# A change to a kernel

A Trainium2 kernel in Tile for eight cores. Each change is traced through the code before it is run; then its result is given, and at the end why.

## The inputs

From the reference program:

~~~python
kernel_name = 'mk_macaron_d2_jaxref_r4_cdb059'
~~~

The reference program's inputs, by name, type and shape, before any split over the cores:

~~~text
L0_attn_emb: bfloat16 [8, 512, 256]
L0_attn_W1: bfloat16 [256, 256]
L0_attn_W2: bfloat16 [256, 256]
L0_attn_W3: bfloat16 [256, 256]
L0_attn_Wo: bfloat16 [256, 256]
L0_ffn_gate_w: bfloat16 [2, 256]
L0_ffn_w1: bfloat16 [2, 256, 1024]
L0_ffn_b1: bfloat16 [2, 1024]
L0_ffn_w2: bfloat16 [2, 1024, 256]
L0_ffn_b2: bfloat16 [2, 256]
L0_ffn_sw1: bfloat16 [256, 1024]
L0_ffn_sb1: bfloat16 [1024]
L0_ffn_sw2: bfloat16 [1024, 256]
L0_ffn_sb2: bfloat16 [256]
L1_attn_Wq: bfloat16 [256, 1024]
L1_attn_Wk: bfloat16 [256, 256]
L1_attn_Wv: bfloat16 [256, 256]
L1_attn_Wo: bfloat16 [1024, 256]
L1_ffn_w_gate: bfloat16 [704, 256]
L1_ffn_w_up: bfloat16 [704, 256]
L1_ffn_w_down: bfloat16 [256, 704]
~~~

## The kernel

This version passes the check below.

~~~python
import math
import numpy as np
import ml_dtypes
import concourse.bass as bass
import concourse.tile as tile
from concourse import mybir
BF = mybir.dt.bfloat16
F32 = mybir.dt.float32
U16 = mybir.dt.uint16
U32 = mybir.dt.uint32
ALU = mybir.AluOpType
ACTF = mybir.ActivationFunctionType
AX = mybir.AxisListType
ALL = ("core_a", "core_b", "hbm")
def input_shard_spec():
    return {
        "L0_attn_emb": (ALL, None, None),
        "L1_ffn_w_down": (ALL, None),
    }
def _consts():
    ident = np.eye(128, dtype=np.float32)
    r0 = np.zeros((128, 128), np.float32)
    for i in range(0, 128, 2):
        r0[i + 1, i] = -1.0
        r0[i, i + 1] = 1.0
    r1 = np.zeros((128, 128), np.float32)
    for h in range(0, 128, 64):
        for i in range(32):
            r1[h + i + 32, h + i] = -1.0
            r1[h + i, h + i + 32] = 1.0
    mats = np.concatenate([ident, r0, r1], axis=1).astype(ml_dtypes.bfloat16)
    inv0 = (1.0 / 10000.0 ** (np.arange(0, 32, 2, dtype=np.float32) / np.float32(32))).astype(np.float32)
    t0 = (np.arange(64)[None, :] * 8 + np.arange(8)[:, None]).astype(np.float32)
    f0 = np.repeat(inv0, 2)[:, None, None] * t0[None]
    f0 = np.tile(f0.reshape(32, 512), (4, 1)).astype(np.float32)
    inv1 = (1.0 / 10000.0 ** (np.arange(0, 64, 2, dtype=np.float32) / np.float32(64))).astype(np.float32)
    f1 = np.concatenate([inv1, inv1])[:, None] * np.arange(512, dtype=np.float32)[None]
    f1 = np.tile(f1, (2, 1)).astype(np.float32)
    tabs = np.concatenate([np.cos(f0), np.sin(f0), np.cos(f1), np.sin(f1)], axis=1).astype(np.float32)
    return mats, tabs
class K:
    pass
def kernel(tc: tile.TileContext, ins: dict, outs: list) -> None:
    nc = tc.nc
    from contextlib import ExitStack
    with ExitStack() as ctx:
        _build(ctx, tc, nc, ins, outs)
def _build(ctx, tc, nc, ins, outs):
    P = 128
    out = outs[0]
    cst = ctx.enter_context(tc.tile_pool(name="cst", bufs=1))
    wk = ctx.enter_context(tc.tile_pool(name="wk", bufs=2))
    sm = ctx.enter_context(tc.tile_pool(name="sm", bufs=4))
    ps = ctx.enter_context(tc.psum_pool(name="ps", bufs=1))
    def big():
        return ps.tile([P, 2, 512], F32, name="big", tag="big", bufs=2)
    def acc():
        return ps.tile([P, 512], F32, name="acc", tag="acc", bufs=3)
    def trp(cols):
        return ps.tile([P, cols], BF, name="trp", tag="tr", bufs=1)
    mats_np, tabs_np = _consts()
    mats_d = nc.inline_tensor(mats_np, name="c_mats")
    tabs_d = nc.inline_tensor(tabs_np, name="c_tabs")
    pid = nc.sync.partition_id()
    xb16 = cst.tile([P, 4, 256], BF, name="xb16")
    nc.sync.dma_start(xb16[:], ins["L0_attn_emb"][0, :, :].rearrange("(t p) e -> p t e", p=P))
    mats = cst.tile([P, 384], BF, name="mats")
    nc.scalar.dma_start(mats[:], mats_d[:, :])
    ident = mats[:, 0:128]
    gw = cst.tile([P, 2, 256], BF, name="gw")
    nc.scalar.dma_start(gw[:], ins["L0_ffn_gate_w"][:, :].partition_broadcast(P))
    bias_r = cst.tile([24, 128], BF, name="bias_r")
    nc.sync.dma_start(bias_r[0:16, :], ins["L0_ffn_b1"][:, :].rearrange("e (j p) -> (e j) p", p=P))
    nc.sync.dma_start(bias_r[16:24, :], ins["L0_ffn_sb1"][:].rearrange("(j p) -> j p", p=P))
    w1 = []
    w2 = []
    for e in range(3):
        a = cst.tile([P, 2, 1024], BF, name=f"w1_{e}")
        b = cst.tile([P, 8, 256], BF, name=f"w2_{e}")
        src1 = ins["L0_ffn_sw1"][:, :] if e == 2 else ins["L0_ffn_w1"][e, :, :]
        src2 = ins["L0_ffn_sw2"][:, :] if e == 2 else ins["L0_ffn_w2"][e, :, :]
        w1.append((a, src1))
        w2.append((b, src2))
    for e in (2, 0, 1):
        nc.sync.dma_start(w1[e][0][:], w1[e][1].rearrange("(k p) n -> p k n", p=P))
        nc.sync.dma_start(w2[e][0][:], w2[e][1].rearrange("(j p) n -> p j n", p=P))
    w1 = [a for a, _ in w1]
    w2 = [a for a, _ in w2]
    b2b = cst.tile([P, 3, 256], BF, name="b2b")
    nc.scalar.dma_start(b2b[:, 0:2, :], ins["L0_ffn_b2"][:, :].partition_broadcast(P))
    nc.scalar.dma_start(b2b[:, 2, :], ins["L0_ffn_sb2"][:].partition_broadcast(P))
    gu_raw = cst.tile([88, 2, 256], BF, name="gu_raw")
    for i, nm in enumerate(("L1_ffn_w_gate", "L1_ffn_w_up")):
        v = ins[nm][:, :].rearrange("(b j) k -> j b k", j=16)
        for jj in range(2):
            nc.sync.dma_start(
                gu_raw[jj * 44 : (jj + 1) * 44, i, :], v[bass.ds(pid * 2 + jj, 1), :, :].rearrange("o b k -> (o b) k")
            )
    dn_raw = cst.tile([32, 704], BF, name="dn_raw")
    nc.sync.dma_start(dn_raw[:], ins["L1_ffn_w_down"][:, :])
    tabs = cst.tile([P, 4, 512], F32, name="tabs")
    nc.sync.dma_start(tabs[:], tabs_d[:, :].rearrange("p (a f) -> p a f", a=4))
    wa_raw = cst.tile([P, 4, 2, 256], BF, name="wa_raw")
    for i, nm in enumerate(("L0_attn_W1", "L0_attn_W2", "L0_attn_W3", "L0_attn_Wo")):
        nc.sync.dma_start(wa_raw[:, i, :, :], ins[nm][:, :].rearrange("(m p) e -> p m e", p=P))
    wq_raw = cst.tile([P, 2, 1024], BF, name="wq_raw")
    nc.sync.dma_start(wq_raw[:], ins["L1_attn_Wq"][:, :].rearrange("(k p) n -> p k n", p=P))
    wkv = cst.tile([P, 2, 2, 256], BF, name="wkv")
    nc.sync.dma_start(wkv[:, :, 0, :], ins["L1_attn_Wk"][:, :].rearrange("(k p) n -> p k n", p=P))
    nc.sync.dma_start(wkv[:, :, 1, :], ins["L1_attn_Wv"][:, :].rearrange("(k p) n -> p k n", p=P))
    wo1 = cst.tile([P, 8, 256], BF, name="wo1")
    nc.sync.dma_start(wo1[:], ins["L1_attn_Wo"][:, :].rearrange("(c p) n -> p c n", p=P))
    X = [cst.tile([P, 256], F32, name=f"X{t}") for t in range(4)]
    for t in range(4):
        nc.gpsimd.tensor_copy(X[t][:], xb16[:, t, :])
    mhalf = cst.tile([P, 2], F32, name="mhalf")
    nc.gpsimd.memset(mhalf[:], -0.5)
    gd = cst.tile([P, 256], F32, name="gd")
    nc.vector.tensor_sub(gd[:], gw[:, 1, :], gw[:, 0, :])
    bt = trp(32)
    nc.tensor.transpose(bt[:, 0:24], bias_r[:], ident[0:24, 0:24])
    bias = cst.tile([P, 24], F32, name="bias")
    nc.vector.tensor_copy(bias[:], bt[:, 0:24])
    wq = cst.tile([P, 2, 1024], BF, name="wq")
    wo_pm = cst.tile([P, 2, 256], BF, name="wo_pm")
    b2h = cst.tile([P, 256], F32, name="b2h")
    nc.gpsimd.tensor_add(b2h[:], b2b[:, 0, :], b2b[:, 1, :])
    nc.gpsimd.tensor_add(b2h[:], b2h[:], b2b[:, 2, :])
    nc.gpsimd.tensor_scalar(b2h[:], b2h[:], 0.5, None, ALU.mult)
    def ln_stats(t):
        st = sm.tile([P, 6], F32, name="st")
        nc.vector.bn_stats(st[:], X[t][:])
        mv = sm.tile([P, 2], F32, name="mv")
        nc.vector.bn_aggr(mv[:], st[:])
        ve = sm.tile([P, 1], F32, name="ve")
        nc.gpsimd.tensor_scalar(ve[:], mv[:, 1:2], 1e-5, None, ALU.add)
        rs = sm.tile([P, 1], F32, name="rs")
        nc.gpsimd.tensor_tensor(rs[:], ve[:], mhalf[:, 0:1], ALU.pow)
        return mv, rs
    def normed(t, dst, mv, rs):
        nc.vector.tensor_scalar(dst, X[t][:], mv[:, 0:1], rs[:], ALU.subtract, ALU.mult)
    flip = [0]
    def evac(dst, src):
        flip[0] ^= 1
        if flip[0]:
            nc.vector.tensor_copy(dst, src)
        else:
            nc.scalar.copy(dst, src)
    def ffn0(hf):
        xT = wk.tile([P, 3, 2, 256], BF, name="xT")
        xpre = []
        for q in range(2):
            t = 2 * hf + q
            mv, rs = ln_stats(t)
            xn = wk.tile([P, 3, 256], BF, name="xn3")
            normed(t, xn[:, 2, :], mv, rs)
            junk = wk.tile([P, 256], F32, name="junk")
            g = sm.tile([P, 1], F32, name="g")
            nc.vector.scalar_tensor_tensor(
                junk[:], X[t][:], mv[:, 0:1], gd[:], ALU.subtract, ALU.mult, accum_out=g[:]
            )
            m1 = sm.tile([P, 1], F32, name="m1")
            nc.vector.tensor_scalar(m1[:], g[:], 0.0, None, ALU.is_gt)
            nc.vector.tensor_scalar(xn[:, 1, :], xn[:, 2, :], m1[:], None, ALU.mult)
            nc.vector.tensor_sub(xn[:, 0, :], xn[:, 2, :], xn[:, 1, :])
            tp = trp(768)
            for e in (2, 0, 1):
                for k in range(2):
                    nc.tensor.transpose(
                        tp[:, (e * 2 + k) * 128 : (e * 2 + k + 1) * 128], xn[:, e, k * 128 : (k + 1) * 128], ident
                    )
            evac(xT[:, :, :, q * 128 : (q + 1) * 128], tp[:].rearrange("p (e k t) -> p e k t", e=3, k=2))
            xp = wk.tile([P, 256], F32, name="xp", bufs=4)
            nc.gpsimd.tensor_add(xp[:], X[t][:], b2h[:])
            xpre.append(xp)
        yield
        ac = [acc(), acc()]
        todo = []
        def second(item):
            n, e, j, hT = item
            for q in range(2):
                nc.tensor.matmul(
                    ac[q][:, 0:256],
                    lhsT=hT[:, q * 128 : (q + 1) * 128],
                    rhs=w2[e][:, j, :],
                    start=(n == 0),
                    stop=(n == 23),
                )
        n = 0
        for e in (2, 0, 1):
            for jp in range(4):
                hp = big()
                for ji in range(2):
                    j = jp * 2 + ji
                    for k in range(2):
                        nc.tensor.matmul(
                            hp[:, ji, 0:256],
                            lhsT=w1[e][:, k, j * 128 : (j + 1) * 128],
                            rhs=xT[:, e, k, :],
                            start=(k == 0),
                            stop=(k == 1),
                        )
                    hT = wk.tile([P, 256], BF, name="hT", bufs=8)
                    bc = bias[:, e * 8 + j : e * 8 + j + 1]
                    if ji == 0:
                        nc.scalar.activation(hT[:], hp[:, ji, 0:256], ACTF.Relu, bias=bc)
                    else:
                        nc.vector.tensor_scalar(hT[:], hp[:, ji, 0:256], bc, 0.0, ALU.add, ALU.max)
                    todo.append((n, e, j, hT))
                    n += 1
                    if len(todo) > 3:
                        second(todo.pop(0))
                    yield
        while todo:
            second(todo.pop(0))
        for q in range(2):
            t = 2 * hf + q
            nc.vector.scalar_tensor_tensor(X[t][:], ac[q][:, 0:256], 0.5, xpre[q][:], ALU.mult, ALU.add)
        yield
    waT = cst.tile([P, 3, 2, 256], BF, name="waT")
    woT = cst.tile([P, 2, 256], BF, name="woT")
    def attn0_weights():
        for m in range(2):
            nc.gpsimd.tensor_copy(
                wo_pm[:, m, :].rearrange("p (q s) -> p q s", q=8),
                wa_raw[:, 3, m, :].rearrange("p (s q) -> p q s", q=8),
            )
        for k in range(2):
            for cp in range(2):
                nc.gpsimd.tensor_copy(
                    wq[:, k, cp * 512 : (cp + 1) * 512].rearrange("p (g e d) -> p g e d", g=4, e=2),
                    wq_raw[:, k, cp * 512 : (cp + 1) * 512].rearrange("p (e g d) -> p g e d", e=2, g=4),
                )
        for i in range(3):
            tp = trp(512)
            for m in range(2):
                for k in range(2):
                    nc.tensor.transpose(
                        tp[:, k * 256 + m * 128 : k * 256 + (m + 1) * 128],
                        wa_raw[:, i, m, k * 128 : (k + 1) * 128],
                        ident,
                    )
            evac(waT[:, i, :, :], tp[:].rearrange("p (k n) -> p k n", k=2))
        tp = trp(512)
        for m in range(2):
            for kc in range(2):
                nc.tensor.transpose(
                    tp[:, kc * 256 + m * 128 : kc * 256 + (m + 1) * 128],
                    wo_pm[:, m, kc * 128 : (kc + 1) * 128],
                    ident,
                )
        evac(woT[:], tp[:].rearrange("p (k n) -> p k n", k=2))
    o0 = cst.tile([P, 2, 2, 256], BF, name="o0")
    def attn0(hh):
        xT = wk.tile([P, 2, 256], BF, name="xTa")
        for q in range(2):
            t = 2 * hh + q
            mv, rs = ln_stats(t)
            xn = wk.tile([P, 256], BF, name="xn1")
            normed(t, xn[:], mv, rs)
            tp = trp(256)
            for k in range(2):
                nc.tensor.transpose(tp[:, k * 128 : (k + 1) * 128], xn[:, k * 128 : (k + 1) * 128], ident)
            evac(xT[:, :, q * 128 : (q + 1) * 128], tp[:].rearrange("p (k t) -> p k t", k=2))
            yield
        qk = big()
        for w in range(2):
            for pb in range(8):
                for g in range(4):
                    for k in range(2):
                        nc.tensor.matmul(
                            qk[32 * g : 32 * g + 32, w, pb * 64 : (pb + 1) * 64],
                            lhsT=waT[:, w, k, pb * 32 : (pb + 1) * 32],
                            rhs=xT[:, k, g * 64 : (g + 1) * 64],
                            start=(k == 0),
                            stop=(k == 1),
                            tile_position=(0, 32 * g),
                        )
                yield
        A = wk.tile([P, 2, 512], BF, name="A0", tag="A")
        B = wk.tile([P, 2, 512], BF, name="B0", tag="B")
        for w in range(2):
            nc.vector.tensor_mul(A[:, w, :], qk[:, w, :], tabs[:, 0, :])
            nc.vector.tensor_mul(B[:, w, :], qk[:, w, :], tabs[:, 1, :])
        rp = big()
        for w in range(2):
            nc.tensor.matmul(rp[:, w, :], lhsT=ident, rhs=A[:, w, :], start=True, stop=False)
            nc.tensor.matmul(rp[:, w, :], lhsT=mats[:, 128:256], rhs=B[:, w, :], start=False, stop=True)
        qkT = wk.tile([P, 2, 512], BF, name="qkT0")
        nc.scalar.copy(
            qkT[:, 0, :].rearrange("p (u b s) -> p b u s", u=2, b=8), rp[:, 0, :].rearrange("p (b u s) -> p b u s", b=8, u=2)
        )
        nc.vector.tensor_copy(qkT[:, 1, :], rp[:, 1, :])
        yield
        vp = acc()
        for g in range(4):
            for o in range(2):
                for k in range(2):
                    nc.tensor.matmul(
                        vp[64 * o : 64 * o + 64, g * 128 : (g + 1) * 128],
                        lhsT=xT[:, k, g * 64 : (g + 1) * 64],
                        rhs=waT[:, 2, k, :].rearrange("p (kt o d) -> p o kt d", o=2, d=32)[:, o, :, :],
                        start=(k == 0),
                        stop=(k == 1),
                    )
        v0 = wk.tile([P, 4, 4, 33], BF, name="v0")
        nc.gpsimd.memset(v0[:], 1.0)
        nc.vector.tensor_copy(v0[:, :, :, 0:32], vp[:].rearrange("p (g kt d) -> p g kt d", g=4, kt=4))
        yield
        ac = [acc(), acc()]
        for pr in range(2):
            ex = wk.tile([P, 4, 2, 512], BF, name="ex", tag="ex")
            for kt in range(4):
                sp = big()
                for gi in range(2):
                    g = 2 * pr + gi
                    nc.tensor.matmul(
                        sp[:, gi, :],
                        lhsT=qkT[32 * g : 32 * g + 32, 1, kt * 128 : (kt + 1) * 128],
                        rhs=qkT[32 * g : 32 * g + 32, 0, :],
                        start=True,
                        stop=True,
                    )
                nc.scalar.activation(ex[:, kt, :, :], sp[:], ACTF.Exp, scale=1.0 / math.sqrt(8.0))
                yield
            for gi in range(2):
                g = 2 * pr + gi
                for u in range(2):
                    for kc in range(2):
                        for kt in range(4):
                            nc.tensor.matmul(
                                ac[u][:, (kc * 4 + g) * 33 : (kc * 4 + g + 1) * 33],
                                lhsT=ex[:, kt, gi, (u * 2 + kc) * 128 : (u * 2 + kc + 1) * 128],
                                rhs=v0[:, g, kt, :],
                                start=(kt == 0),
                                stop=(kt == 3),
                            )
                yield
        for u in range(2):
            av = ac[u][:, 0:264].rearrange("p (kc g d) -> p kc g d", kc=2, g=4)
            rd = sm.tile([P, 2, 4, 1], F32, name="rd0")
            nc.vector.reciprocal(rd[:], av[:, :, :, 32:33])
            nc.vector.tensor_mul(
                o0[:, u, :, hh * 128 : (hh + 1) * 128].rearrange("p kc (g d) -> p kc g d", g=4),
                av[:, :, :, 0:32],
                rd[:].to_broadcast([P, 2, 4, 32]),
            )
        yield
    def attn0_out():
        for u in range(2):
            for st in range(2):
                t = u * 2 + st
                f = acc()
                for kc in range(2):
                    nc.tensor.matmul(
                        f[:, 0:256],
                        lhsT=woT[:, kc, st * 128 : (st + 1) * 128],
                        rhs=o0[:, u, kc, :],
                        start=(kc == 0),
                        stop=(kc == 1),
                    )
                nc.vector.tensor_add(X[t][:], X[t][:], f[:, 0:256])
    def quant_w(dst, src, rows, nb):
        n = nb * 16
        am = sm.tile([P, 44], F32, name="am_w", bufs=2)
        nc.vector.tensor_reduce(am[0:rows, 0:nb], src, axis=AX.X, op=ALU.max, apply_absolute_value=True)
        sc = sm.tile([P, 44], F32, name="sc_w", bufs=2)
        nc.vector.tensor_scalar(sc[0:rows, 0:nb], am[0:rows, 0:nb], 1.0 / 6.0, 1e-12, ALU.mult, ALU.max)
        iv = sm.tile([P, 44], F32, name="iv_w", bufs=2)
        nc.vector.reciprocal(iv[0:rows, 0:nb], sc[0:rows, 0:nb])
        nc.vector.tensor_scalar(iv[0:rows, 0:nb], iv[0:rows, 0:nb], 1.0 - 2.0**-22, None, ALU.mult)
        v = wk.tile([P, 704], F32, name="v_w", bufs=1)
        C = wk.tile([P, 704], F32, name="C_w", bufs=1)
        vv = v[0:rows, 0:n].rearrange("p (b j) -> p b j", j=16)
        cv = C[0:rows, 0:n].rearrange("p (b j) -> p b j", j=16)
        nc.vector.tensor_mul(vv, src, iv[0:rows, 0:nb].unsqueeze(2).to_broadcast([rows, nb, 16]))
        nc.vector.tensor_scalar(
            C[0:rows, 0:n].bitcast(U32), v[0:rows, 0:n].bitcast(U32), 0x7F800000, 0x00400000, ALU.bitwise_and, ALU.bitwise_or
        )
        nc.vector.tensor_scalar(C[0:rows, 0:n], C[0:rows, 0:n], 2.0**22, 1.5 * 2.0**22, ALU.mult, ALU.max)
        nc.vector.tensor_add(v[0:rows, 0:n], v[0:rows, 0:n], C[0:rows, 0:n])
        nc.vector.tensor_sub(v[0:rows, 0:n], v[0:rows, 0:n], C[0:rows, 0:n])
        nc.vector.tensor_mul(dst, vv, sc[0:rows, 0:nb].unsqueeze(2).to_broadcast([rows, nb, 16]))
    def quant_a(dst, src, nb):
        n = nb * 16
        am = sm.tile([P, 44], F32, name="am")
        nc.vector.tensor_reduce(
            am[:, 0:nb], src.rearrange("p j b -> p b j"), axis=AX.X, op=ALU.max, apply_absolute_value=True
        )
        sc = sm.tile([P, 44], F32, name="sc")
        nc.vector.tensor_scalar(sc[:, 0:nb], am[:, 0:nb], 1.0 / 6.0, 1e-12, ALU.mult, ALU.max)
        s16 = sm.tile([P, 44], BF, name="s16")
        nc.vector.tensor_copy(s16[:, 0:nb], sc[:, 0:nb])
        i16 = sm.tile([P, 44], BF, name="i16")
        with nc.allow_low_precision("bf16 reciprocal of the block scale"):
            nc.vector.reciprocal(i16[:, 0:nb], sc[:, 0:nb])
        v = wk.tile([P, 704], BF, name="v_a")
        C = wk.tile([P, 704], BF, name="C_a")
        r = wk.tile([P, 704], BF, name="r_a")
        def jb(x):
            return x[:, 0:n].rearrange("p (j b) -> p j b", j=16)
        def bc(x):
            return x[:, 0:nb].unsqueeze(1).to_broadcast([P, 16, nb])
        nc.vector.tensor_mul(jb(v), src, bc(i16))
        nc.vector.tensor_scalar(C[:, 0:n].bitcast(U16), v[:, 0:n].bitcast(U16), 0x7F80, 0x0040, ALU.bitwise_and, ALU.bitwise_or)
        nc.vector.tensor_scalar(C[:, 0:n], C[:, 0:n], 64.0, 96.0, ALU.mult, ALU.max)
        nc.vector.tensor_add(r[:, 0:n], v[:, 0:n], C[:, 0:n])
        nc.vector.tensor_sub(r[:, 0:n], r[:, 0:n], C[:, 0:n])
        nc.vector.tensor_mul(dst, jb(r), bc(s16))
    NG = 544
    mine = cst.tile([P, NG], BF, name="mine")
    G = cst.tile([P, 8, NG], BF, name="G")
    def fp4_weights():
        nc.gpsimd.memset(mine[:], 0.0)
        guq = cst.tile([88, 2, 256], BF, name="guq")
        for i in range(2):
            quant_w(
                guq[:, i, :].rearrange("p (j b) -> p b j", j=16),
                gu_raw[:, i, :].rearrange("p (b j) -> p b j", j=16),
                88,
                16,
            )
        dnq = cst.tile([32, 704], BF, name="dnq")
        quant_w(
            dnq[:, :].rearrange("p (j b) -> p b j", j=16),
            dn_raw[:, :].rearrange("p (b j) -> p b j", j=16),
            32,
            44,
        )
        tp = trp(544)
        for i in range(2):
            for k in range(2):
                o = i * 176 + k * 88
                nc.tensor.transpose(tp[:, o : o + 88], guq[:, i, k * 128 : (k + 1) * 128], ident[0:88, 0:88])
        for c in range(6):
            w = 128 if c < 5 else 64
            o = 352 + c * 32
            nc.tensor.transpose(tp[0:w, o : o + 32], dnq[:, c * 128 : c * 128 + w], ident[0:32, 0:32])
        nc.vector.tensor_copy(mine[:, 0:512], tp[:, 0:512])
        nc.vector.tensor_copy(mine[0:64, 512:544], tp[0:64, 512:544])
        with tc.collective(replica_groups=[list(range(8))], shared_outs=[G[:]], sems=1) as cc:
            (recv,) = cc.sems
            inc = cc.remote_dma_broadcast_einops(G[:], mine[:], remote_sem=recv, repeat="R p f -> S p R f")
            cc.wait_inc(recv, inc, acquire=[G[:]])
    def ffn1(t, dst):
        mv, rs = ln_stats(t)
        xn = wk.tile([P, 256], BF, name="xn4", tag="xn1")
        nc.vector.tensor_scalar(
            xn[:].rearrange("p (j b) -> p b j", j=16),
            X[t][:].rearrange("p (b j) -> p b j", j=16),
            mv[:, 0:1],
            rs[:],
            ALU.subtract,
            ALU.mult,
        )
        xq = wk.tile([P, 256], BF, name="xq")
        quant_a(xq[:].rearrange("p (j b) -> p j b", j=16), xn[:].rearrange("p (j b) -> p j b", j=16), 16)
        tp = trp(256)
        for k in range(2):
            nc.tensor.transpose(tp[:, k * 128 : (k + 1) * 128], xq[:, k * 128 : (k + 1) * 128], ident)
        yield
        xqT = wk.tile([P, 2, 128], BF, name="xqT")
        nc.scalar.copy(xqT[:], tp[:].rearrange("p (k t) -> p k t", k=2))
        yield
        h = wk.tile([P, 2, 352], BF, name="h1")
        for hv in range(2):
            gu = big()
            for i in range(2):
                for k in range(2):
                    nc.tensor.matmul(
                        gu[:, i, 0:352],
                        lhsT=xqT[:, k, :],
                        rhs=G[:, hv * 4 : hv * 4 + 4, i * 176 + k * 88 : i * 176 + (k + 1) * 88],
                        start=(k == 0),
                        stop=(k == 1),
                    )
            th = wk.tile([P, 352], BF, name="th")
            nc.scalar.activation(th[:], gu[:, 0, 0:352], ACTF.Tanh, scale=0.5)
            s = wk.tile([P, 352], BF, name="sg")
            nc.vector.scalar_tensor_tensor(s[:], th[:], 1.0, gu[:, 0, 0:352], ALU.add, ALU.mult)
            nc.vector.tensor_mul(h[:, hv, :], s[:], gu[:, 1, 0:352])
            yield
        hq = wk.tile([P, 704], BF, name="hq")
        quant_a(hq[:].rearrange("p (j b) -> p j b", j=16), h[:].rearrange("p a (j b) -> p (a j) b", j=8), 44)
        yield
        tp = trp(768)
        for c in range(6):
            w = 128 if c < 5 else 64
            nc.tensor.transpose(tp[0:w, c * 128 : (c + 1) * 128], hq[:, c * 128 : c * 128 + w], ident)
        hT = wk.tile([P, 6, 128], BF, name="hqT")
        nc.scalar.copy(hT[:, 0:5, :], tp[:, 0:640].rearrange("p (c t) -> p c t", c=5))
        nc.scalar.copy(hT[0:64, 5, :], tp[0:64, 640:768])
        a = acc()
        for c in range(6):
            w = 128 if c < 5 else 64
            nc.tensor.matmul(
                a[:, 0:256],
                lhsT=hT[0:w, c, :],
                rhs=G[0:w, :, 352 + c * 32 : 352 + (c + 1) * 32],
                start=(c == 0),
                stop=(c == 5),
            )
        nc.vector.scalar_tensor_tensor(dst, a[:, 0:256], 0.25, X[t][:], ALU.mult, ALU.add)
        yield
    xT1 = cst.tile([P, 2, 512], BF, name="xT1")
    qT = cst.tile([P, 8, 512], BF, name="qT")
    kT = cst.tile([P, 2, 512], BF, name="kT")
    v1 = cst.tile([P, 4, 4, 65], BF, name="v1")
    def attn1_pre(hf):
        if hf == 0:
            nc.gpsimd.memset(v1[:], 1.0)
        ts = slice(hf * 256, hf * 256 + 256)
        for q in range(2):
            t = 2 * hf + q
            mv, rs = ln_stats(t)
            xn = wk.tile([P, 256], BF, name="xn1")
            normed(t, xn[:], mv, rs)
            tp = trp(256)
            for k in range(2):
                nc.tensor.transpose(tp[:, k * 128 : (k + 1) * 128], xn[:, k * 128 : (k + 1) * 128], ident)
            evac(xT1[:, :, t * 128 : (t + 1) * 128], tp[:].rearrange("p (k t) -> p k t", k=2))
            yield
        todo = []
        def second(item):
            i, A, B = item
            rp = acc()
            nc.tensor.matmul(rp[:], lhsT=ident, rhs=A[:], start=True, stop=False)
            nc.tensor.matmul(rp[:], lhsT=mats[:, 256:384], rhs=B[:], start=False, stop=True)
            dst = kT[:, :, ts] if i == 0 else qT[:, 2 * (i - 1) : 2 * i, ts]
            nc.scalar.copy(dst, rp[:].rearrange("p (m t) -> p m t", m=2))
        for i in range(5):
            qp = acc()
            for m in range(2):
                for k in range(2):
                    if i == 0:
                        lt = wkv[:, k, 0, m * 128 : (m + 1) * 128]
                    else:
                        mm = (i - 1) * 2 + m
                        lt = wq[:, k, mm * 128 : (mm + 1) * 128]
                    nc.tensor.matmul(
                        qp[:, m * 256 : (m + 1) * 256], lhsT=lt, rhs=xT1[:, k, ts], start=(k == 0), stop=(k == 1)
                    )
            A = wk.tile([P, 2, 256], BF, name="A1", tag="A")
            B = wk.tile([P, 2, 256], BF, name="B1", tag="B")
            qv = qp[:].rearrange("p (m t) -> p m t", m=2)
            nc.vector.tensor_mul(A[:], qv, tabs[:, 2, ts].unsqueeze(1).to_broadcast([P, 2, 256]))
            nc.vector.tensor_mul(B[:], qv, tabs[:, 3, ts].unsqueeze(1).to_broadcast([P, 2, 256]))
            todo.append((i, A, B))
            if len(todo) > 1:
                second(todo.pop(0))
            yield
        while todo:
            second(todo.pop(0))
        for q in range(2):
            t = 2 * hf + q
            vp = acc()
            for k in range(2):
                nc.tensor.matmul(
                    vp[:, 0:256],
                    lhsT=xT1[:, k, t * 128 : (t + 1) * 128],
                    rhs=wkv[:, k, 1, :],
                    start=(k == 0),
                    stop=(k == 1),
                )
            nc.vector.tensor_copy(v1[:, t, :, 0:64], vp[:, 0:256].rearrange("p (c d) -> p c d", c=4))
            yield
    def attn1(qt):
        o = wk.tile([P, 1024], BF, name="o1")
        todo = []
        def av(item):
            cp, ex = item
            for e in range(2):
                c = 2 * cp + e
                ac = acc()
                for g in range(4):
                    for kt in range(4):
                        nc.tensor.matmul(
                            ac[:, g * 65 : (g + 1) * 65],
                            lhsT=ex[:, kt, e, g * 128 : (g + 1) * 128],
                            rhs=v1[:, kt, c, :],
                            start=(kt == 0),
                            stop=(kt == 3),
                        )
                a = ac[:, 0:260].rearrange("p (g d) -> p g d", g=4)
                rd = sm.tile([P, 4, 1], F32, name="rd1")
                nc.vector.reciprocal(rd[:], a[:, :, 64:65])
                nc.vector.tensor_mul(
                    o[:, c * 256 : (c + 1) * 256].rearrange("p (g d) -> p g d", g=4),
                    a[:, :, 0:64],
                    rd[:].to_broadcast([P, 4, 64]),
                )
        for cp in range(2):
            ex = wk.tile([P, 4, 2, 512], BF, name="ex1", tag="ex")
            for kt in range(4):
                sp = big()
                for e in range(2):
                    nc.tensor.matmul(
                        sp[:, e, :],
                        lhsT=kT[64 * e : 64 * e + 64, cp, kt * 128 : (kt + 1) * 128],
                        rhs=qT[64 * e : 64 * e + 64, cp * 4 : cp * 4 + 4, qt * 128 : (qt + 1) * 128],
                        start=True,
                        stop=True,
                    )
                nc.scalar.activation(ex[:, kt, :, :], sp[:], ACTF.Exp, scale=0.125)
                yield
            todo.append((cp, ex))
            if len(todo) > 1:
                av(todo.pop(0))
                yield
        av(todo.pop(0))
        yield
        tp = trp(1024)
        for c in range(8):
            nc.tensor.transpose(tp[:, c * 128 : (c + 1) * 128], o[:, c * 128 : (c + 1) * 128], ident)
        oT = wk.tile([P, 8, 128], BF, name="oT")
        nc.vector.tensor_copy(oT[:], tp[:].rearrange("p (c t) -> p c t", c=8))
        f = acc()
        for c in range(8):
            nc.tensor.matmul(f[:, 0:256], lhsT=oT[:, c, :], rhs=wo1[:, c, :], start=(c == 0), stop=(c == 7))
        nc.vector.tensor_add(X[qt][:], X[qt][:], f[:, 0:256])
        yield
    def run(*gens):
        gens = [iter(g) for g in gens]
        while gens:
            for g in list(gens):
                try:
                    next(g)
                except StopIteration:
                    gens.remove(g)
    def chain(*gens):
        for g in gens:
            yield from g
    def send(t):
        with tc.collective(replica_groups=[list(range(8))], shared_outs=[every[t][:]], sems=1) as cc:
            (recv,) = cc.sems
            inc = cc.remote_dma_broadcast_einops(every[t][:], Y[t][:], remote_sem=recv, repeat="R p f -> S p R f")
            cc.wait_inc(recv, inc, acquire=[every[t][:]])
        nc.sync.dma_start(out[:, t * 128 : (t + 1) * 128, :].rearrange("r p f -> p r f"), every[t][:])
        yield
    every = [cst.tile([P, 8, 256], BF, name=f"every{t}", tag=f"every{t % 2}") for t in range(4)]
    Y = [cst.tile([P, 256], BF, name=f"Y{t}") for t in range(4)]
    run(ffn0(0))
    attn0_weights()
    run(attn0(0), ffn0(1))
    fp4_weights()
    run(attn0(1))
    attn0_out()
    run(ffn0(0))
    run(chain(ffn1(0, X[0][:]), ffn1(1, X[1][:])), ffn0(1))
    run(chain(ffn1(2, X[2][:]), ffn1(3, X[3][:])), attn1_pre(0))
    run(attn1_pre(1))
    run(attn1(0))
    for t in range(1, 4):
        run(chain(ffn1(t - 1, Y[t - 1][:]), send(t - 1)), attn1(t))
    run(chain(ffn1(3, Y[3][:]), send(3)))
~~~

## The check

Each version is built for the chip and then run in the instruction-level simulator with its race detector on. The run must end, and the outputs must be finite and agree with the reference within bounds. A version can fail by a data race, a semaphore race, a deadlock, NaN or inf, wrong values, a read of memory that it has not written, or a refusal by the build. The simulator fills memory that was never written with NaN and refuses most reads of bytes that still belong to an earlier tile. Tile gives a tile its slot at its first write; tiles of one tag take their slots in the order in which the code first writes them, while other ready work may be reordered; a deadlock over slots is found when the kernel is built. The race detector takes semaphore waits and drains, with what follows from them, as order. Queue order serves between TensorE's matmuls and transposes, except in the row-tile case below; on another engine it does not order a compute instruction's write after an earlier compute instruction's read, whatever the distance. It also counts as data races, when nothing orders them, two engines on one PSUM bank and 32-partition quadrant, reads included; two matmuls from different row tiles of one tiling mode into one bank and quadrant; and two Pool instructions in which different Q7 cores both read or both write the same 16 partitions, the cores being counted from each operand's start partition. A wait on an engine's compute instruction covers its earlier compute instructions. Most reads of SBUF or PSUM bytes last written under another tensor's name are refused, padding included.

## Change 1, to the kernel above

~~~diff
--- before.py
+++ after.py
@@ -8,6 +8,7 @@
 F32 = mybir.dt.float32
 U16 = mybir.dt.uint16
 U32 = mybir.dt.uint32
+I32 = mybir.dt.int32
 ALU = mybir.AluOpType
 ACTF = mybir.ActivationFunctionType
 AX = mybir.AxisListType
@@ -146,6 +147,44 @@
             nc.vector.tensor_copy(dst, src)
         else:
             nc.scalar.copy(dst, src)
+    den = cst.tile([P, 96], F32, name="den")
+    flags = cst.tile([P, 8, 2], BF, name="flags")
+    ones = cst.tile([P, 128], BF, name="ones")
+    nc.gpsimd.memset(ones[:], 1.0)
+    def guard_send():
+        lo = sm.tile([P, 96], F32, name="lo", bufs=1)
+        nc.vector.tensor_scalar(lo[:], den[:], 1e-30, None, ALU.is_gt)
+        ok = sm.tile([P, 96], BF, name="okb", bufs=1)
+        nc.vector.scalar_tensor_tensor(ok[:], den[:], 1e30, lo[:], ALU.is_lt, ALU.mult)
+        okm = sm.tile([P, 1], F32, name="okm", bufs=1)
+        nc.vector.tensor_reduce(okm[:], ok[:], axis=AX.X, op=ALU.min)
+        bad = sm.tile([P, 2], BF, name="bad", bufs=1)
+        nc.vector.tensor_scalar(bad[:], okm[:].to_broadcast([P, 2]), -1.0, 1.0, ALU.mult, ALU.add)
+        a = acc()
+        nc.tensor.matmul(a[:, 0:2], lhsT=ones[:], rhs=bad[:], start=True, stop=True)
+        fl = sm.tile([P, 2], BF, name="fl", bufs=1)
+        nc.vector.tensor_copy(fl[:], a[:, 0:2])
+        with tc.collective(replica_groups=[list(range(8))], shared_outs=[flags[:]], sems=1) as cc:
+            (recv,) = cc.sems
+            inc = cc.remote_dma_broadcast_einops(flags[:], fl[:], remote_sem=recv, repeat="R p f -> S p R f")
+            cc.wait_inc(recv, inc, acquire=[flags[:]])
+    def guard_value():
+        m = sm.tile([1, 1], I32, name="anybad", bufs=1)
+        nc.vector.tensor_reduce(m[:], flags[0:1, :, :], axis=AX.XY, op=ALU.max)
+        return nc.values_load(m[0:1, 0:1], min_val=0, max_val=128)
+    def true_max_exp(dst, lhsT, rhs, scale):
+        sp = big()
+        nc.tensor.matmul(sp[:, 0, :], lhsT=lhsT, rhs=rhs, start=True, stop=True)
+        mx = sm.tile([P, 1], F32, name="mx")
+        nc.vector.tensor_reduce(mx[:], sp[:, 0, :], axis=AX.X, op=ALU.max)
+        nm = sm.tile([P, 1], F32, name="nm")
+        nc.vector.tensor_scalar(nm[:], mx[:], -scale, None, ALU.mult)
+        e = wk.tile([P, 512], BF, name="esafe", tag="A")
+        nc.scalar.activation(e[:], sp[:, 0, :], ACTF.Exp, bias=nm[:], scale=scale)
+        tp = trp(512)
+        for kt in range(4):
+            nc.tensor.transpose(tp[:, kt * 128 : (kt + 1) * 128], e[:, kt * 128 : (kt + 1) * 128], ident)
+        nc.scalar.copy(dst, tp[:].rearrange("p (k q) -> p k q", k=4))
     def ffn0(hf):
         xT = wk.tile([P, 3, 2, 256], BF, name="xT")
         xpre = []
@@ -251,7 +290,7 @@
                 )
         evac(woT[:], tp[:].rearrange("p (k n) -> p k n", k=2))
     o0 = cst.tile([P, 2, 2, 256], BF, name="o0")
-    def attn0(hh):
+    def attn0(hh, safe=False):
         xT = wk.tile([P, 2, 256], BF, name="xTa")
         for q in range(2):
             t = 2 * hh + q
@@ -310,7 +349,17 @@
         ac = [acc(), acc()]
         for pr in range(2):
             ex = wk.tile([P, 4, 2, 512], BF, name="ex", tag="ex")
-            for kt in range(4):
+            if safe:
+                for gi in range(2):
+                    g = 2 * pr + gi
+                    for c in range(4):
+                        true_max_exp(
+                            ex[:, :, gi, c * 128 : (c + 1) * 128],
+                            qkT[32 * g : 32 * g + 32, 0, c * 128 : (c + 1) * 128],
+                            qkT[32 * g : 32 * g + 32, 1, :],
+                            1.0 / math.sqrt(8.0),
+                        )
+            for kt in range(0 if safe else 4):
                 sp = big()
                 for gi in range(2):
                     g = 2 * pr + gi
@@ -338,12 +387,13 @@
                 yield
         for u in range(2):
             av = ac[u][:, 0:264].rearrange("p (kc g d) -> p kc g d", kc=2, g=4)
-            rd = sm.tile([P, 2, 4, 1], F32, name="rd0")
-            nc.vector.reciprocal(rd[:], av[:, :, :, 32:33])
+            o = (hh * 2 + u) * 8
+            rd = den[:, o : o + 8].rearrange("p (kc g d) -> p kc g d", kc=2, d=1)
+            nc.vector.reciprocal(rd, av[:, :, :, 32:33])
             nc.vector.tensor_mul(
                 o0[:, u, :, hh * 128 : (hh + 1) * 128].rearrange("p kc (g d) -> p kc g d", g=4),
                 av[:, :, :, 0:32],
-                rd[:].to_broadcast([P, 2, 4, 32]),
+                rd.to_broadcast([P, 2, 4, 32]),
             )
         yield
     def attn0_out():
@@ -564,7 +614,7 @@
                 )
             nc.vector.tensor_copy(v1[:, t, :, 0:64], vp[:, 0:256].rearrange("p (c d) -> p c d", c=4))
             yield
-    def attn1(qt):
+    def attn1(qt, safe=False):
         o = wk.tile([P, 1024], BF, name="o1")
         todo = []
         def av(item):
@@ -582,16 +632,26 @@
                             stop=(kt == 3),
                         )
                 a = ac[:, 0:260].rearrange("p (g d) -> p g d", g=4)
-                rd = sm.tile([P, 4, 1], F32, name="rd1")
-                nc.vector.reciprocal(rd[:], a[:, :, 64:65])
+                s0 = 32 + qt * 16 + c * 4
+                rd = den[:, s0 : s0 + 4].unsqueeze(2)
+                nc.vector.reciprocal(rd, a[:, :, 64:65])
                 nc.vector.tensor_mul(
                     o[:, c * 256 : (c + 1) * 256].rearrange("p (g d) -> p g d", g=4),
                     a[:, :, 0:64],
-                    rd[:].to_broadcast([P, 4, 64]),
+                    rd.to_broadcast([P, 4, 64]),
                 )
         for cp in range(2):
             ex = wk.tile([P, 4, 2, 512], BF, name="ex1", tag="ex")
-            for kt in range(4):
+            if safe:
+                for e in range(2):
+                    for g in range(4):
+                        true_max_exp(
+                            ex[:, :, e, g * 128 : (g + 1) * 128],
+                            qT[64 * e : 64 * e + 64, cp * 4 + g, qt * 128 : (qt + 1) * 128],
+                            kT[64 * e : 64 * e + 64, cp, :],
+                            0.125,
+                        )
+            for kt in range(0 if safe else 4):
                 sp = big()
                 for e in range(2):
                     nc.tensor.matmul(
@@ -631,13 +691,13 @@
         for g in gens:
             yield from g
     def send(t):
-        with tc.collective(replica_groups=[list(range(8))], shared_outs=[every[t][:]], sems=1) as cc:
+        every = cst.tile([P, 8, 256], BF, name="every", tag="every", bufs=2)
+        with tc.collective(replica_groups=[list(range(8))], shared_outs=[every[:]], sems=1) as cc:
             (recv,) = cc.sems
-            inc = cc.remote_dma_broadcast_einops(every[t][:], Y[t][:], remote_sem=recv, repeat="R p f -> S p R f")
-            cc.wait_inc(recv, inc, acquire=[every[t][:]])
-        nc.sync.dma_start(out[:, t * 128 : (t + 1) * 128, :].rearrange("r p f -> p r f"), every[t][:])
-        yield
-    every = [cst.tile([P, 8, 256], BF, name=f"every{t}", tag=f"every{t % 2}") for t in range(4)]
+            inc = cc.remote_dma_broadcast_einops(every[:], Y[t][:], remote_sem=recv, repeat="R p f -> S p R f")
+            cc.wait_inc(recv, inc, acquire=[every[:]])
+        nc.sync.dma_start(out[:, t * 128 : (t + 1) * 128, :].rearrange("r p f -> p r f"), every[:])
+        yield
     Y = [cst.tile([P, 256], BF, name=f"Y{t}") for t in range(4)]
     run(ffn0(0))
     attn0_weights()
@@ -652,4 +712,15 @@
     run(attn1(0))
     for t in range(1, 4):
         run(chain(ffn1(t - 1, Y[t - 1][:]), send(t - 1)), attn1(t))
+    guard_send()
     run(chain(ffn1(3, Y[3][:]), send(3)))
+    anybad = guard_value()
+    with tc.If(anybad != 0):
+        for t in range(4):
+            nc.gpsimd.tensor_copy(X[t][:], xb16[:, t, :])
+        run(chain(ffn0(0), ffn0(1), attn0(0, True), attn0(1, True)))
+        attn0_out()
+        run(chain(ffn0(0), ffn0(1)))
+        run(chain(*[ffn1(t, X[t][:]) for t in range(4)], attn1_pre(0), attn1_pre(1)))
+        for t in range(4):
+            run(chain(attn1(t, True), ffn1(t, Y[t][:]), send(t)))
~~~

### Trace

1. The hunks, in order.
- `I32` is added.
- New `cst` tiles appear: `den` [128,96] F32, `flags` [128,8,2] BF and `ones` [128,128] BF, the last memset on gpsimd.
- New helpers: `guard_send` (DVE chain, one `acc` tile, a broadcast into `flags`), `guard_value` (reduce to I32, register load) and `true_max_exp` (tags `big`, `A`, `tr`, plus `mx`, `nm`).
- `attn0` and `attn1` gain `safe`; their reciprocals now go into slices of `den` instead of `rd0`/`rd1`.
- `send` creates `every` itself, tag `every`, `bufs=2`; the old four-tile list with two one-slot tags is removed.
- The tail calls `guard_send()` before the last `ffn1`/`send`, then loads `anybad` and has a `tc.If` that holds a full recomputation.

2. Is every byte of `den` written before `guard_send` reads all 96 columns?
- `attn0`: `o = (hh * 2 + u) * 8` gives 0, 8, 16, 24, each 8 wide, so columns 0..31.
- `attn1`: `s0 = 32 + qt * 16 + c * 4`. For qt=0, c=0 it is 32; for qt=2, c=1 it is 68; for qt=3, c=3 it is 92, ending at 96.
- The call follows `run(..., attn1(3))`, so all writers on the main path come before it in code. The 96 columns are covered exactly and nothing unwritten is read.

3. Do the new views have the right shape? `den[:, o:o+8]` rearranged with kc=2, d=1 gives [128,2,4,1], matching `av[:, :, :, 32:33]`. `den[:, s0:s0+4].unsqueeze(2)` gives [128,4,1], matching `a[:, :, 64:65]`. Both broadcasts go to the former shapes. The values are what `rd` held.

4. `guard_send` by values. Each `den` entry is the reciprocal of a sum of exps, a moderate positive number for ordinary scores. `lo` is 1, `(den < 1e30) * lo` is 1, the minimum `okm` is 1 and `bad = okm * -1 + 1` is 0.
- The matmul with `ones` sums 128 partitions into `a[:, 0:2]`, with start and stop both set, so the result overwrites.
- `fl` is at most 128, which is exact in bf16. Its operands are SBUF bf16 in and PSUM F32 out, and VectorE evacuates it. The Trainium skill bars GpSimd and DMA from PSUM; neither touches it here.

5. Could the `acc` tile of `guard_send` deadlock? There are three slots. `attn1(3)` has ended, its last user `f` being read by `tensor_add`, and the `ffn1(2)` accumulator was read into `Y[2]`. All releases depend only on earlier code. PSUM stays at 4 (`big`) + 3 + 1 = 8 banks.

6. `flags`: who writes it, and is the read ordered? Eight cores each broadcast `fl[:]` [128,2] into [128,8,2] with `repeat="R p f -> S p R f"`, the same form as `every`. `cc.wait_inc(recv, inc, acquire=[flags[:]])` stands between arrival and `tensor_reduce(m[:], flags[0:1, :, :], axis=AX.XY)`. All 16 elements of partition 0 come from this broadcast. `m` is [1,1] I32, a maximum rather than a sum, so no low-precision addition arises; the range 0..128 matches the load's bounds.

7. Can cores disagree on the branch, leaving some in the collectives inside the `If` and others not? Each core receives all eight flags, its own included, and takes the maximum. The inputs to the decision are the same on all cores, so the branch is uniform. With step 4's zero, none enters it.

8. `send` and slot reuse. `every` is created four times on the main path with two slots: t=0 slot 0, t=1 slot 1, t=2 needs slot 0 back, t=3 slot 1. The old tags `every0`/`every1` with one slot each had the same alternation.
- Could a peer write slot 0 while the output DMA of t=0 still reads it? The tile for t=2 is a new tile named in `shared_outs`, so its local slot depends on the release after that `dma_start`. The peers' permission comes from the collective's ready signal, which belongs to that shared output. The lines that grant it are the same `with tc.collective(...)` call, and the reader remains registered on the tile.
- Sharing the name `every` across generations is harmless: each broadcast fills all 8×256 columns before the read.

9. Space. Persistent tiles come to about 109.5 KB, `wk` to about 89.2 KB and `sm` to about 4.5 KB, some 203 KB against about 213 KB usable (208 KiB). `every` stays 2×4096 bytes. New: 384 + 32 + 256, the guard scratch of some 700, and `mx`/`nm`, less `rd0`/`rd1`; under 2 KB. There are several KB to spare.

10. The branch must still build. `true_max_exp` as called in `attn0`: lhsT is [32,128] at partition 32g, rhs [32,512], and output one bank `sp[:, 0, :]`. Do different row tiles meet in one bank?
- Consecutive calls alternate `big` slots, and the third call's write waits on the reduce and activation that read the first. A TensorE write with a foreign read in between is ordered by Tile's semaphores.
- DVE reads `sp` for `mx`, and ACT reads it only after `nm`, which needs `mx`; so the two engines do not read the bank together.

11. Orientation in the branch: `e` is [query, key]; four transposes make tp[key, kt*128+query]; `dst` is [128,4,128], i.e. `ex[key, kt, query]`, as `lhsT=ex[:, kt, gi, ...]` expects. `esafe` [128,512] shares tag `A` with 1024-column tiles, slots taking the maximum. `A0`'s readers (the `rp` matmuls) come earlier, so no slot cycle forms. `tp` here needs the single `tr` slot, freed by each `nc.scalar.copy`. In `attn0`, two `acc` slots are first written only at the value matmuls, after `vp` can be released.

12. Recomputation inputs: `xb16`, weights, `G` and `tabs` are never overwritten, and `X[t]` is reset from `xb16` first. `v0`, `o0` and `v1` are rewritten in full. The `send` calls inside the branch repeat step 8's pattern. Does a collective within `tc.If` meet a refusal? The printed lines contain no operand that breaks an engine or memory rule; how the builder treats this combination is not shown and stays a residual risk.

13. Weighing. No certain fault was met. The riskiest new access is the read of remotely written `flags` that steers control flow, closed by `cc.wait_inc(recv, inc, acquire=[flags[:]])`. The remaining doubt is the build of collectives inside the conditional block. The forecast is that the version passes, the branch not being taken.

Verdict before the run: it passes the check (chance of passing: 72 in 100).

### Result

The version passed the check.

## Why change 1 passed

A near version deadlocked:

~~~text
concourse.bass_interp.DeadlockException: Deadlock detected!
Tile every2_190 (needed by I-3026, InstRemoteDMABroadcastHostgenTriggerAnt from kernel.py::694) is waiting for a slot of tag 'every0' of pool 'cst' (bufs=1); all of that tag's slots are held by every0_188.
If the tiles on a line above must be live at the same time, raise bufs= for their tag or give some of them another tag.
Core 0, ins I-3028, InstRemoteDMABroadcastHostgenTriggerAnt from kernel.py::696 deadlocked waiting for instruction I-3026, InstRemoteDMABroadcastHostgenTriggerAnt from kernel.py::694 to complete in instruction I-3028
[cut]
~~~

From that version to this one:

~~~diff
--- before.py
+++ after.py
@@ -692,11 +692,11 @@
             yield from g
     def send(t):
-        with tc.collective(replica_groups=[list(range(8))], shared_outs=[every[t][:]], sems=1) as cc:
+        every = cst.tile([P, 8, 256], BF, name="every", tag="every", bufs=2)
+        with tc.collective(replica_groups=[list(range(8))], shared_outs=[every[:]], sems=1) as cc:
             (recv,) = cc.sems
-            inc = cc.remote_dma_broadcast_einops(every[t][:], Y[t][:], remote_sem=recv, repeat="R p f -> S p R f")
-            cc.wait_inc(recv, inc, acquire=[every[t][:]])
-        nc.sync.dma_start(out[:, t * 128 : (t + 1) * 128, :].rearrange("r p f -> p r f"), every[t][:])
-        yield
-    every = [cst.tile([P, 8, 256], BF, name=f"every{t}", tag=f"every{t % 2}") for t in range(4)]
+            inc = cc.remote_dma_broadcast_einops(every[:], Y[t][:], remote_sem=recv, repeat="R p f -> S p R f")
+            cc.wait_inc(recv, inc, acquire=[every[:]])
+        nc.sync.dma_start(out[:, t * 128 : (t + 1) * 128, :].rearrange("r p f -> p r f"), every[:])
+        yield
     Y = [cst.tile([P, 256], BF, name=f"Y{t}") for t in range(4)]
     run(ffn0(0))
~~~

The riskiest place is the output buffer of `send(t)`, since the change calls `send` again for t = 0 to 3 inside `tc.If(anybad != 0)`. In the near version the four tiles were made once: `every0` and `every2` shared tag `every0`, `every1` and `every3` shared `every1`, one slot each. The call for t = 2 needs the slot that `every0` holds, but the branch still writes and reads that same tile object later in the code. Its slot cannot be released before those later accesses, and they come after `every2` in order. The message names the wait and the holder, though not the later accesses: `every2_190` waits for a slot of tag `every0`, "all of that tag's slots are held by every0_188". In the kernel before the change the same tags were safe, because each tile was used by one `send` only.

The line `every = cst.tile([P, 8, 256], BF, name="every", tag="every", bufs=2)` inside `send` gives each call its own tile. Eight tiles then pass through two slots, each releasable after its own `dma_start`, and the main path and the branch no longer share an `every` tile. The rule, that a tile keeps its slot until its last accessor, comes from the release that depends on all accessors; the message agrees. SBUF use stays 2 × 4096 bytes per partition.

On a chip. No chip run of this version is shown, and a pass in the simulator leaves that open.

The trace in hindsight. Steps 8 and 12 carry the outcome: fresh tiles per `send`, and the branch's calls repeating that pattern. The real reason is only half reached: step 8 counts the four main-path tiles and likens them to the old tags, without asking what the branch's reuse of fixed tiles would do to their lifetimes. Step 8's remark about the peers' permission rests on builder behaviour that is not printed, and step 12 leaves collectives inside `tc.If` open. The result settles that the build accepts them and that the deadlock is gone. Whether the branch arm computes right values is not run as far as the printed evidence shows.

To carry over. When a change calls a helper again later, in a branch too, check that tiles made once outside it do not share a slot with one another: the second use keeps the first tile alive past the tile that needs its slot.
